# A change to a kernel

A Trainium2 kernel in raw Bass for eight cores. Each change is traced through the code before it is run; then its result is given, and at the end why.

## The inputs

The reference program's inputs, by name, type and shape, before any split over the cores:

~~~text
x: float32 [1, 2048, 256]
ctx_768: float32 [1, 1601, 192]
g_xattn: float32 [1]
g_ffn: float32 [1]
L0_xattn_Wq: float32 [256, 256]
L0_xattn_bq: float32 [256]
L0_xattn_Wk: float32 [192, 256]
L0_xattn_bk: float32 [256]
L0_xattn_Wv: float32 [192, 256]
L0_xattn_bv: float32 [256]
L0_xattn_Wo: float32 [256, 256]
L0_xattn_bo: float32 [256]
L0_ffn_router_W: float32 [2, 256, 6]
L0_ffn_router_b: float32 [2, 6]
L0_ffn_gate_bias: float32 [2, 6]
L0_ffn_exp_Wup: float32 [6, 256, 256]
L0_ffn_exp_bup: float32 [6, 256]
L0_ffn_exp_Wg: float32 [6, 256, 256]
L0_ffn_exp_bg: float32 [6, 256]
L0_ffn_exp_Wdown: float32 [6, 256, 256]
L0_ffn_exp_bdown: float32 [6, 256]
L0_ffn_share_Wup: float32 [256, 512]
L0_ffn_share_bup: float32 [512]
L0_ffn_share_Wg: float32 [256, 256]
L0_ffn_share_bg: float32 [256]
L0_ffn_share_Wdown: float32 [256, 256]
L0_ffn_share_bdown: float32 [256]
L0_ffn_norm_w: float32 [2, 256]
~~~

## The kernel

This version passes the check below. Parts that the changes do not touch are left out, as marked.

~~~python
from contextlib import ExitStack
import numpy as np
import concourse.bass as bass
from concourse import mybir
F32 = mybir.dt.float32
F32R = mybir.dt.float32r
ALU = mybir.AluOpType
ACT = mybir.ActivationFunctionType
AX = mybir.AxisListType
CORES = 8
P = 128
D = 256
C = D // P
NTOK = 2048
TOK = NTOK // CORES
TILES = TOK // P
DC = 192
DR = DC - P
KEYS = 1601
KPAD = KEYS + 1
KB = (KEYS + P - 1) // P
YN_HALF = (range(0, 7), range(7, KB))
SW = KEYS // 4
SB = [(0, SW), (SW, 2 * SW), (2 * SW, 3 * SW), (3 * SW, KPAD)]
TGRP = [range(0, 2), range(2, 6), range(6, 10), range(10, KB)]
NE = 6
ROUNDS = 2
UNITS = 2 + NE
SHARED = (1, 2)
DOWNS = UNITS - 1
DCOUNT = DOWNS - 1 + TILES
SCALE = 1.0 / float(np.sqrt(D // 8))
LN_EPS = 1e-5
RMS_EPS = 1e-6
A, B, E, A_LO = 0, 1, 2, 3
Y, YB, Y_LO, YE = 0, 1, 2, 3
PASSES = ((A, Y), (A_LO, Y), (A, Y_LO), (B, YB), (E, YE))
ONE_HI, ONE_LO = 64, 96
HI, LO = 0, 1
SUM_COL = DC
WQ = 0
WK = WQ + C * D
WV = WK + C * 3 * P
WO = WV + C * D
WA = WO + C * D
WARM = 2 * P
ATT_PARTS = (slice(WQ, WK), slice(WK, WV), slice(WV, WO), slice(WO, WA))
MAT = C * D
WMATS = [3, 4] + [3] * (NE - 1)
WSETS = len(WMATS)
LATE_SETS = (5, 6)
SPLIT_ORDER = [(0, 0), (1, 0), (0, 1), (1, 1), (1, 2), (2, 0), (3, 0), (2, 1), (0, 2), (4, 0), (3, 1), (1, 3),
               (5, 0), (4, 1), (2, 2), (6, 0), (5, 1), (3, 2), (6, 1), (4, 2), (5, 2), (6, 2)]
BEFORE_NORM = 6
BQ = 0
BU = BQ + C
BG = BU + C * UNITS
NCOL = BG + C * UNITS
R_RB = 0
R_GB = R_RB + NE * ROUNDS
R_G = R_GB + NE * ROUNDS
NROW = R_G + 2
W_HI, W_LO, W_HI2 = 0, 32, 64
TWO_HI, TWO_LO = 31, 96
LN_BANKS, Q_BANKS, Z_BANKS, VO_BANK = (0, 3), (1, 2), (0, 3, 1), 7
SCORE = ((4, 5, 6, 7), (0, 1, 2, 3))
U_BANK, UT_BANK, OUT_BANK = (4, 7), 5, (6, 4)
H_BANKS, G_BANKS, D_BANKS, R_BANK = (0, 1, 2), (3, 4), (5, 6), 7
XS_BANKS = (D_BANKS[0], G_BANKS[1])
WARM_START, WARM_GAP, WARM_NORM = 20, 3, 16
def weight_set(k):
    return k if k < SHARED[1] else k - 1
def up_mat(k):
    return 1 if k == SHARED[1] else 0
def gate_mat(k):
    return 2 if k in SHARED else 1
def down_mat(k):
    return 3 if k in SHARED else 2
def down_index(r, k):
    return DOWNS * r + (0 if k == 0 else k - 1)
def expert(k):
    return 0 if k == 0 else k - len(SHARED)
def late_unit(k):
    return 0 if k == 3 else k - 2
def wait(eng, sem, value):
    if value > 0:
        eng.wait_ge(sem, value)
def build(nc, x, ctxT, ctx, w_att, b_o, w_ffn, cols, rows, w_router, b_down, norm_rows, out):
    with ExitStack() as stack:
        place = [(nc.sbuf_base + 31) // 32 * 32]
        def at(name, shape, dt, offset):
            return nc.alloc_sbuf_tensor_at(name, shape, dt, offset=offset)
        def sb(name, shape, dt=F32):
            size = 4 * int(np.prod(shape[1:]))
            t = at(name, shape, dt, place[0])
            place[0] += (size + 31) // 32 * 32
            return t
        def sem(name):
            return stack.enter_context(nc.semaphore(name))
# ... lines 100 to 104 left out
        tri = sb("tri", [P, NE, NE])
        tanh_g = sb("tanh_g", [P, 2])
# ... lines 107 to 114 left out
        rsum = sb("rsum", [P, TILES])
        rsum2 = sb("rsum2", [P, TILES])
        rinv = sb("rinv", [P, TILES])
        scale_out = sb("scale_out", [P, TILES])
        bmax = sb("bmax", [P, TILES, 4])
        rmax = sb("rmax", [P, TILES])
        negm = sb("negm", [P, TILES])
        bn6 = sb("bn6", [P, 2, TILES, 6])
        mv = sb("mv", [P, 2, TILES, 2])
        var = sb("var", [P, 2, TILES])
        rstd = sb("rstd", [P, 2, TILES])
        sums = sb("sums", [P, TILES])
        root = sb("root", [P, TILES])
        rt_g = sb("rt_g", [P, TILES, NE])
        rt_b = sb("rt_b", [P, TILES, NE])
        rt_gt = sb("rt_gt", [P, TILES, NE, NE])
        rt_eq = sb("rt_eq", [P, TILES, NE, NE])
        rt_c = sb("rt_c", [P, TILES, NE])
        rt_s = sb("rt_s", [P, TILES])
        rt_w = sb("rt_w", [P, TILES, NE])
        rt_n = sb("rt_n", [P, TILES, NE])
        rt_wf = sb("rt_wf", [P, TILES, NE])
        x_in = sb("x_in", [P, TILES, D])
        u_low = at("u_low", [P, TILES, D], F32, place[0])
        x2 = sb("x2", [P, TILES, D])
        state = sb("state", [P, TILES, D])
# ... lines 141 to 159 left out
        def place_set(s):
            w_hi[s] = sb(f"w_hi{s}", [P, WMATS[s] * MAT], F32R)
            w_raw[s] = at(f"w_raw{s}", [P, WMATS[s] * MAT], F32, place[0])
            w_lo[s] = sb(f"w_lo{s}", [P, WMATS[s] * MAT], F32R)
# ... lines 164 to 184 left out
        as0 = sb("as0", [P, C, TOK])
        a_hi = sb("a_hi", [P, 3, C, TOK], F32R)
        a_lo = sb("a_lo", [P, 3, C, TOK], F32R)
        acc = sb("acc", [P, TILES, D + 1])
        sq = sb("sq", [P, TILES, D + 1])
        wT = sb("wT", [P, TOK], F32R)
        assert place[0] <= end, (place[0], end)
        assert end <= nc.sbuf_usable_end, (end, nc.sbuf_usable_end)
        ps = stack.enter_context(nc.psum_tensor("ps", [P, 8, 512], F32))
        ld_cols, ld_rows, ld_norm, ld_bo, ld_small = (sem(n) for n in (
            "ld_cols", "ld_rows", "ld_norm", "ld_bo", "ld_small"))
        ld_x = [sem(f"ld_x{t}") for t in range(TILES)]
        ld_wa = [sem(f"ld_wa{n}") for n in range(len(ATT_PARTS))]
        ld_y = [sem(f"ld_y{b}") for b in range(len(SB))]
        ld_yn = [sem(f"ld_yn{h}") for h in range(2)]
        ld_w = [sem(f"ld_w{s}") for s in range(WSETS)]
        out_done = sem("out_done")
        zeroed, ident_done, warm_done, pads_done, tri_done, half_done, one_rows, twos, small_hi, small_lo = (sem(n) for n in (
            "zeroed", "ident_done", "warm_done", "pads_done", "tri_done", "half_done", "one_rows", "twos", "small_hi", "small_lo"))
# ... lines 204 to 207 left out
        w_split_hi = [sem(f"w_split_hi{s}") for s in range(WSETS)]
        w_split_lo = [sem(f"w_split_lo{s}") for s in range(WSETS)]
        tanh_done = sem("tanh_done")
        ln_st, ln_ag, ln_var, ln_rs, ln_done, lnT_mm, lnT_hi, lnT_lo = (sem(n) for n in (
            "ln_st", "ln_ag", "ln_var", "ln_rs", "ln_done", "lnT_mm", "lnT_hi", "lnT_lo"))
        q_mm, q_act, q_dve, z_mm, z_act, z_dve = (sem(n) for n in ("q_mm", "q_act", "q_dve", "z_mm", "z_act", "z_dve"))
        wvo_mm, wvo_sum, wvo_act, wvo_dve = (sem(n) for n in ("wvo_mm", "wvo_sum", "wvo_act", "wvo_dve"))
        s_mm, s_max, s_max4, s_neg, s_exp = (sem(n) for n in ("s_mm", "s_max", "s_max4", "s_neg", "s_exp"))
        t_mm, t_act, t_dve = (sem(n) for n in ("t_mm", "t_act", "t_dve"))
        sum_done, inv_done, gate_done, u_part, u_mm, u_dve, uT_mm, uT_act, uT_dve, o_mm, o_x2 = (sem(n) for n in (
            "sum_done", "inv_done", "gate_done", "u_part", "u_mm", "u_dve", "uT_mm", "uT_act", "uT_dve", "o_mm", "o_x2"))
        xT_mm, xs_act, xs_dve = (sem(n) for n in ("xT_mm", "xs_act", "xs_dve"))
        h_mm, h_act, h_dve, g_mm, g_act, a_mul, a_sum, a_act, a_dve, a_pool, d_mm = (sem(n) for n in (
            "h_mm", "h_act", "h_dve", "g_mm", "g_act", "a_mul", "a_sum", "a_act", "a_dve", "a_pool", "d_mm"))
        y_dve = [sem(f"y_dve{t}") for t in range(TILES)]
        r_mm, r_chain, r_tanh, r_sig, r_ready, wT_mm, wT_act = (sem(n) for n in (
            "r_mm", "r_chain", "r_tanh", "r_sig", "r_ready", "wT_mm", "wT_act"))
        eps_done, sq_act, ms_pool, y_norm, e_w, f_dve = (sem(n) for n in (
            "eps_done", "sq_act", "ms_pool", "y_norm", "e_w", "f_dve"))
        def f(ap):
            return ap.bitcast(F32)
        def mat(m):
            return slice(m * MAT, m * MAT + MAT)
        def yn_half(v, h):
            return v[:, YN_HALF[h][0]:YN_HALF[h][-1] + 1, :]
        def turned(t):
            return ps[:, XS_BANKS[t], 0:D].rearrange("p (c n) -> p c n", c=C)
        def down_place(r, k, t):
            if k == UNITS - 1:
                return (H_BANKS[(UNITS * r + k - 1) % 3], G_BANKS[0])[t], 0
            return D_BANKS[down_index(r, k) % 2], t * D
        block = stack.enter_context(nc.Block())
        @block.sync
        def _(sp):
            for t in range(TILES):
# ... lines 243 to 251 left out
            for h in range(2):
                sp.dma_start(yn_half(yn_raw[:, :, LO, :], h), yn_half(ctx, h)).then_inc(ld_yn[h], 16)
            sp.dma_start(rowp[:], rows.broadcast_to([P, NROW])).then_inc(ld_rows, 16)
            sp.dma_start(w_raw[0][:], w_ffn[:, 0:WMATS[0] * MAT]).then_inc(ld_w[0], 16)
            sp.dma_start(wr_raw[:], w_router).then_inc(ld_small, 16)
# ... lines 257 to 261 left out
            for s in range(1, WSETS):
                if s == LATE_SETS[0]:
                    sp.wait_ge(s_mm, TILES * len(SB))
                sp.dma_start(w_raw[s][:], w_ffn[:, first:first + WMATS[s] * MAT]).then_inc(ld_w[s], 16)
                first += WMATS[s] * MAT
                if s == 1:
                    sp.dma_start(w_rows[:], norm_rows.broadcast_to([P, ROUNDS * D])).then_inc(ld_norm, 16)
            ot = out.rearrange("(t p) d -> p t d", p=P)
            for t in range(TILES):
                sp.wait_ge(f_dve, t + 1)
                sp.dma_start(ot[:, t, :], x2[:, t, :]).then_inc(out_done, 16)
            sp.wait_ge(out_done, 16 * TILES)
        @block.gpsimd
        def _(pool):
# ... lines 276 to 288 left out
            def ln_root(n, t):
                pool.wait_ge(ln_var, TILES * n + t + 1)
                nc.gpsimd.tensor_tensor(rstd[:, n, t:t + 1], var[:, n, t:t + 1], half[:], ALU.pow).then_inc(ln_rs, 1)
            for t in range(TILES):
                ln_root(0, t)
# ... lines 294 to 306 left out
            nc.gpsimd.memset(u32[:], 0.0).then_inc(zeroed, 1)
            nc.gpsimd.memset(tri[:], 0.0).then_inc(zeroed, 1)
            nc.gpsimd.memset(wp[:], 0.0).then_inc(zeroed, 1)
            pool.wait_ge(zeroed, 6)
# ... lines 311 to 327 left out
            def set_low(s, m):
                pool.wait_ge(w_split_hi[s], m + 1)
                nc.gpsimd.tensor_tensor(w_lo[s][:, mat(m)], w_raw[s][:, mat(m)], f(w_hi[s][:, mat(m)]),
                                        ALU.subtract).then_inc(w_split_lo[s], 1)
# ... lines 332 to 339 left out
            def norm_root(r, t):
                pool.wait_ge(sq_act, TILES * r + t + 1)
                nc.gpsimd.tensor_tensor(root[:, t:t + 1], sums[:, t:t + 1], half[:], ALU.pow).then_inc(ms_pool, 1)
# ... lines 343 to 351 left out
        def _(act):
            def weights_high(n):
                act.wait_ge(ld_wa[n], 16)
                nc.scalar.copy(wa_hi[:, ATT_PARTS[n]], wa_raw[:, ATT_PARTS[n]]).then_inc(wa_split_hi[n], 1)
            def context_high(b):
                lo, hi = SB[b]
                act.wait_ge(ld_y[b], 16)
                nc.scalar.copy(yk[:, Y:YB + 1, lo:hi], y_raw[:, :, lo:hi]).then_inc(y_hi, 1)
            def rows_high(h):
                act.wait_ge(ld_yn[h], 16)
                nc.scalar.copy(yn_half(yn[:, :, HI, :], h), yn_half(yn_raw[:, :, LO, :], h)).then_inc(yn_split_hi, 1)
            def set_high(s, m):
                act.wait_ge(ld_w[s], 16)
                nc.scalar.copy(w_hi[s][:, mat(m)], w_raw[s][:, mat(m)]).then_inc(w_split_hi[s], 1)
            weights_high(0)
            weights_high(2)
            weights_high(3)
            for c in range(C):
                act.wait_ge(lnT_mm, c + 1)
                nc.scalar.copy(xT_hi[:, c, :], ps[:, LN_BANKS[c], 0:TOK]).then_inc(lnT_hi, 1)
            weights_high(1)
            act.wait_ge(ld_cols, 16)
            for c in range(C):
                act.wait_ge(q_mm, c + 1)
                nc.scalar.activation(q_hi[:, c, :], ps[:, Q_BANKS[c], 0:TOK], ACT.Identity,
                                     bias=colp[:, BQ + c:BQ + c + 1]).then_inc(q_act, 1)
            context_high(0)
            context_high(1)
            for part in (A, B, E):
                act.wait_ge(z_mm, part + 1)
                nc.scalar.copy(zt[:, part, :], ps[:, Z_BANKS[part], 0:TOK]).then_inc(z_act, 1)
            context_high(2)
            context_high(3)
            rows_high(0)
            rows_high(1)
            act.wait_ge(ld_rows, 16)
            nc.scalar.activation(tanh_g[:], rowp[:, R_G:R_G + 2], ACT.Tanh).then_inc(tanh_done, 1)
            def exponent(t):
                act.wait_ge(s_neg, t + 1)
                first = SCORE[t][0]
                nc.scalar.activation(prob[t][:, 0:3 * SW].rearrange("p (b n) -> p b n", b=3), ps[:, first:first + 3, 0:SW],
                                     ACT.Exp, bias=negm[:, t:t + 1], scale=SCALE,
                                     accum_out=rsum[:, t:t + 1]).then_inc(s_exp, 1)
                nc.scalar.activation(prob[t][:, 3 * SW:KEYS], ps[:, first + 3, 0:KEYS - 3 * SW], ACT.Exp,
                                     bias=negm[:, t:t + 1], scale=SCALE,
                                     accum_out=rsum2[:, t:t + 1]).then_inc(s_exp, 1)
            def probs_high(t, i):
                n, k0 = len(TGRP[i]) * P, TGRP[i][0] * P
                act.wait_ge(t_mm, 4 * t + i + 1)
                nc.scalar.copy(pT_hi[t][:, k0:k0 + n], ps[:, SCORE[t][i], 0:n]).then_inc(t_act, 1)
            def values_high(t):
                act.wait_ge(uT_mm, t + 1)
                nc.scalar.copy(uT_hi[:, t], ps[:, UT_BANK, t * D:t * D + D].rearrange("p (c n) -> p c n", c=C)).then_inc(uT_act, 1)
            def sets_high(first, end):
                for s, m in SPLIT_ORDER[first:end]:
                    set_high(s, m)
            exponent(0)
            act.wait_ge(wvo_sum, 1)
            nc.scalar.copy(wvo_hi[:], vo[:].rearrange("p (c n) -> p c n", c=C)).then_inc(wvo_act, 1)
            for i in range(4):
                probs_high(0, i)
# ... lines 413 to 419 left out
            sets_high(2, 3)
            act.wait_ge(half_done, 1)
            nc.scalar.activation(warm[:], half[:], ACT.Silu)
            sets_high(3, 5)
            values_high(1)
            sets_high(5, 11)
            def input_high(r, t):
                act.wait_ge(xT_mm, TILES * r + t + 1)
                nc.scalar.copy(xT_hi[:, :, t * P:t * P + P], turned(t)).then_inc(xs_act, 1)
            def after_up(r, k):
                n = UNITS * r + k
                wait(act, g_mm, n - 1)
                act.wait_ge(h_mm, n + 1)
                for c in range(C):
                    nc.scalar.activation(h_hi[:, n % 2, c, :], ps[:, H_BANKS[n % 3], c * TOK:c * TOK + TOK], ACT.Identity,
                                         bias=colp[:, BU + C * k + c:BU + C * k + c + 1]).then_inc(h_act, 1)
            def after_gate(r, k):
                n = UNITS * r + k
                wait(act, a_mul, C * (n - 1))
                act.wait_ge(g_mm, n + 1)
                for c in range(C):
                    nc.scalar.activation(sg[:, n % 2, c, :], ps[:, G_BANKS[n % 2], c * TOK:c * TOK + TOK], ACT.Silu,
                                         bias=colp[:, BG + C * k + c:BG + C * k + c + 1]).then_inc(g_act, 1)
            def activated_high(r, k):
                n, m = UNITS * r + k, down_index(r, k)
                if m >= 3:
                    round_, unit = divmod(m - 3, DOWNS)
                    act.wait_ge(d_mm, DCOUNT * round_ + unit + 1 + (TILES - 1 if unit == DOWNS - 1 else 0))
                if k == UNITS - 1:
                    for c in range(C):
                        act.wait_ge(a_mul, C * n + c + 1)
                        nc.scalar.copy(a_hi[:, m % 3, c], aa[:, m % 2, c]).then_inc(a_act, 1)
                else:
                    if k == SHARED[1]:
                        act.wait_ge(a_sum, r + 1)
                    else:
                        act.wait_ge(a_mul, C * n + C)
                    nc.scalar.copy(a_hi[:, m % 3], aa[:, m % 2]).then_inc(a_act, C)
            def squares(r, t):
                act.wait_ge(eps_done, 1)
                act.wait_ge(y_dve[t], DOWNS * (r + 1))
                nc.scalar.activation(sq[:, t, :], acc[:, t, :], ACT.Square, scale=1.0 / float(np.sqrt(D)), accum_out=sums[:, t:t + 1]).then_inc(sq_act, 1)
            LATER = [14, 15, 17, 18, 19, 20, 21, 22, 22]
            for r in range(ROUNDS):
                for t in range(TILES):
                    input_high(r, t)
                if r == 0:
                    sets_high(11, 13)
                after_up(r, 0)
                if r == 0:
                    sets_high(13, 14)
                for k in range(UNITS):
                    if k == 4:
                        act.wait_ge(wT_mm, r + 1)
                        nc.scalar.copy(wT[:], ps[:, R_BANK, 0:TOK]).then_inc(wT_act, 1)
                    if k < UNITS - 1:
                        after_up(r, k + 1)
                    if k == SHARED[1]:
                        activated_high(r, 0)
                    after_gate(r, k)
                    if k == 1:
                        act.wait_ge(r_sig, r + 1)
                        nc.scalar.activation(rt_w[:], rt_w[:], ACT.Tanh, scale=0.5).then_inc(r_tanh, 1)
                    if k == 3:
                        activated_high(r, SHARED[1])
# ... lines 485 to 491 left out
        def _(dve):
            nc.vector.memset(f(warm_rows[:]), 1.0).then_inc(warm_done, 1)
            for t in range(TILES):
                dve.wait_ge(ld_x[t], 16)
                nc.vector.bn_stats(bn6[:, 0, t, :], x_in[:, t, :]).then_inc(ln_st, 1)
                dve.wait_ge(ln_st, t + 1)
                nc.vector.bn_aggr(mv[:, 0, t, :], bn6[:, 0, t, :]).then_inc(ln_ag, 1)
                dve.wait_ge(ln_ag, t + 1)
                nc.vector.tensor_scalar(var[:, 0, t:t + 1], mv[:, 0, t, 1:2], LN_EPS, None, ALU.add).then_inc(ln_var, 1)
            def weights_low(n):
                dve.wait_ge(wa_split_hi[n], 1)
                nc.vector.tensor_tensor(wa_lo[:, ATT_PARTS[n]], wa_raw[:, ATT_PARTS[n]], f(wa_hi[:, ATT_PARTS[n]]),
                                        ALU.subtract).then_inc(wa_split_lo[n], 1)
            def context_low(b):
                lo, hi = SB[b]
                dve.wait_ge(y_hi, b + 1)
                nc.vector.tensor_tensor(yk[:, Y_LO, lo:hi], y_raw[:, 0, lo:hi], f(yk[:, Y, lo:hi]), ALU.subtract).then_inc(y_lo, 1)
            for t in range(TILES):
                dve.wait_ge(ln_rs, t + 1)
                nc.vector.tensor_scalar(ln_xn[:, t, :], x_in[:, t, :], mv[:, 0, t, 0:1], rstd[:, 0, t:t + 1],
                                        ALU.subtract, ALU.mult).then_inc(ln_done, 1)
            weights_low(0)
            weights_low(2)
# ... lines 515 to 520 left out
            for c in range(C):
                dve.wait_ge(q_act, c + 1)
                nc.vector.scalar_tensor_tensor(out=q_lo[:, c, :], in0=ps[:, Q_BANKS[c], 0:TOK],
                                               scalar=colp[:, BQ + c:BQ + c + 1], in1=f(q_hi[:, c, :]),
                                               op0=ALU.add, op1=ALU.subtract).then_inc(q_dve, 1)
            dve.wait_ge(wvo_mm, 1)
            dve.wait_ge(ld_bo, 16)
            nc.vector.tensor_tensor(vo[:], ps[:, VO_BANK, :], bo_rows[:], ALU.add).then_inc(wvo_sum, 1)
            context_low(0)
            dve.wait_ge(z_act, 1)
            nc.vector.tensor_tensor(zt[:, A_LO, :], ps[:, Z_BANKS[A], 0:TOK], f(zt[:, A, :]), ALU.subtract).then_inc(z_dve, 1)
            for part, rows_ in ((B, slice(DR, P)), (E, slice(ONE_LO, ONE_LO + 1))):
                dve.wait_ge(z_act, part + 1)
                nc.vector.tensor_tensor(zt[rows_, part, :], ps[rows_, Z_BANKS[part], 0:TOK], f(zt[rows_, part, :]),
                                        ALU.subtract).then_inc(z_dve, 1)
                if part == B:
                    context_low(1)
            def bank_max(t, b):
                lo, hi = SB[b]
                dve.wait_ge(s_mm, 4 * t + b + 1)
                nc.vector.tensor_reduce(bmax[:, t, b:b + 1], ps[:, SCORE[t][b], 0:min(hi, KEYS) - lo], AX.X,
                                        ALU.max).then_inc(s_max, 1)
            def neg_max(t):
                dve.wait_ge(s_max, 4 * t + 4)
                nc.vector.tensor_reduce(rmax[:, t:t + 1], bmax[:, t, :], AX.X, ALU.max).then_inc(s_max4, 1)
                dve.wait_ge(s_max4, t + 1)
                nc.vector.tensor_scalar(negm[:, t:t + 1], rmax[:, t:t + 1], -SCALE, None, ALU.mult).then_inc(s_neg, 1)
            def probs_low(t, i):
                n, k0 = len(TGRP[i]) * P, TGRP[i][0] * P
                dve.wait_ge(t_act, 4 * t + i + 1)
                nc.vector.tensor_tensor(pT_lo[t][:, k0:k0 + n], ps[:, SCORE[t][i], 0:n], f(pT_hi[t][:, k0:k0 + n]),
                                        ALU.subtract).then_inc(t_dve, 1)
            def inverse(t):
                one = slice(t, t + 1)
                total = u32[:, t, SUM_COL:SUM_COL + 1]
                dve.wait_ge(s_exp, 2 * t + 2)
                if t == 0:
                    dve.wait_ge(zeroed, 6)
                    dve.wait_ge(tanh_done, 1)
                nc.vector.tensor_tensor(total, rsum[:, one], rsum2[:, one], ALU.add).then_inc(sum_done, 1)
                dve.wait_ge(sum_done, t + 1)
                nc.vector.reciprocal(rinv[:, one], total).then_inc(inv_done, 1)
                dve.wait_ge(inv_done, t + 1)
                nc.vector.tensor_tensor(scale_out[:, one], rinv[:, one], tanh_g[:, 0:1], ALU.mult).then_inc(gate_done, 1)
            def values(t):
                dve.wait_ge(u_mm, t + 1)
                nc.vector.tensor_copy(u_low[:, t, 0:DC], ps[:, U_BANK[t], DC:2 * DC]).then_inc(u_part, 1)
                dve.wait_ge(u_part, t + 1)
                nc.vector.tensor_tensor(u32[:, t, 0:DC], ps[:, U_BANK[t], 0:DC], u_low[:, t, 0:DC], ALU.add).then_inc(u_dve, 1)
            def values_low(t):
                dve.wait_ge(uT_act, t + 1)
                nc.vector.tensor_tensor(uT_lo[:, t], ps[:, UT_BANK, t * D:t * D + D].rearrange("p (c n) -> p c n", c=C),
                                        f(uT_hi[:, t]), ALU.subtract).then_inc(uT_dve, 1)
            def residual(t):
                dve.wait_ge(o_mm, t + 1)
                dve.wait_ge(gate_done, t + 1)
                nc.vector.scalar_tensor_tensor(out=x2[:, t, :], in0=ps[:, OUT_BANK[t], 0:D], scalar=scale_out[:, t:t + 1],
                                               in1=x_in[:, t, :], op0=ALU.mult, op1=ALU.add).then_inc(o_x2, 1)
                dve.wait_ge(o_x2, t + 1)
                nc.vector.bn_stats(bn6[:, 1, t, :], x2[:, t, :]).then_inc(ln_st, 1)
            def variance(t):
                dve.wait_ge(ln_st, TILES + t + 1)
                nc.vector.bn_aggr(mv[:, 1, t, :], bn6[:, 1, t, :]).then_inc(ln_ag, 1)
                dve.wait_ge(ln_ag, TILES + t + 1)
                nc.vector.tensor_scalar(var[:, 1, t:t + 1], mv[:, 1, t, 1:2], LN_EPS, None, ALU.add).then_inc(ln_var, 1)
            def normed(t):
                dve.wait_ge(ln_rs, TILES + t + 1)
                nc.vector.tensor_scalar(state[:, t, :], x2[:, t, :], mv[:, 1, t, 0:1], rstd[:, 1, t:t + 1],
                                        ALU.subtract, ALU.mult).then_inc(ln_done, 1)
            def rows_low():
                dve.wait_ge(yn_split_hi, 1)
                nc.vector.tensor_tensor(yn_half(yn[:, :, LO, :], 0), yn_half(yn_raw[:, :, LO, :], 0), f(yn_half(yn[:, :, HI, :], 0)),
                                        ALU.subtract).then_inc(yn_split_lo[0], 1)
            context_low(2)
            bank_max(0, 0)
            context_low(3)
            for b in range(1, 4):
# ... lines 598 to 626 left out
            def input_low(r, t):
                dve.wait_ge(xs_act, TILES * r + t + 1)
                nc.vector.tensor_tensor(xT_lo[:, :, t * P:t * P + P], turned(t), f(xT_hi[:, :, t * P:t * P + P]),
                                        ALU.subtract).then_inc(xs_dve, 1)
            def h_low(r, k):
                n = UNITS * r + k
                dve.wait_ge(h_act, C * n + C)
                for c in range(C):
                    nc.vector.scalar_tensor_tensor(out=h_lo[:, n % 2, c, :], in0=ps[:, H_BANKS[n % 3], c * TOK:c * TOK + TOK],
                                                   scalar=colp[:, BU + C * k + c:BU + C * k + c + 1],
                                                   in1=f(h_hi[:, n % 2, c, :]), op0=ALU.add, op1=ALU.subtract).then_inc(h_dve, 1)
            def activated(r, k):
                n, m = UNITS * r + k, down_index(r, k)
                if k != SHARED[0]:
                    wait(dve, a_dve, C * (m - 1))
                for c in range(C):
                    dve.wait_ge(g_act, C * n + c + 1)
                    dst = as0[:, c, :] if k == SHARED[0] else aa[:, m % 2, c, :]
                    nc.vector.scalar_tensor_tensor(out=dst, in0=ps[:, H_BANKS[n % 3], c * TOK:c * TOK + TOK],
                                                   scalar=colp[:, BU + C * k + c:BU + C * k + c + 1],
                                                   in1=sg[:, n % 2, c, :], op0=ALU.add, op1=ALU.mult).then_inc(a_mul, 1)
            def shared_sum(r):
                dve.wait_ge(a_mul, C * (UNITS * r + SHARED[1]) + C)
                m = down_index(r, SHARED[1])
                nc.vector.tensor_tensor(aa[:, m % 2], aa[:, m % 2], as0[:], ALU.add).then_inc(a_sum, 1)
            def activated_low(r, k):
                m = down_index(r, k)
                chunks = slice(1, C) if k == UNITS - 1 else slice(0, C)
                dve.wait_ge(a_act, C * m + C)
                nc.vector.tensor_tensor(a_lo[:, m % 3, chunks], aa[:, m % 2, chunks], f(a_hi[:, m % 3, chunks]),
                                        ALU.subtract).then_inc(a_dve, C)
            CHAIN = 12
            def link(instruction, r, step):
                instruction.then_inc(r_chain, 1)
                dve.wait_ge(r_chain, CHAIN * r + step)
            def selected(r):
                def per_tile(first):
                    return rowp[:, first + r * NE:first + r * NE + NE].unsqueeze(1).broadcast_to([P, TILES, NE])
                if r == 0:
                    dve.wait_ge(ld_rows, 16)
                    dve.wait_ge(tri_done, 1)
                dve.wait_ge(r_mm, TILES * (r + 1))
                gates = ps[:, R_BANK, 0:TILES * P].rearrange("p (t n) -> p t n", t=TILES)
                link(nc.vector.tensor_tensor(rt_g[:], gates[:, :, 0:NE], per_tile(R_RB), ALU.add), r, 1)
                link(nc.vector.tensor_tensor(rt_g[:], gates[:, :, NE:2 * NE], rt_g[:], ALU.add), r, 2)
                link(nc.vector.tensor_tensor(rt_b[:], rt_g[:], per_tile(R_GB), ALU.add), r, 3)
                mine = rt_b[:].unsqueeze(3).broadcast_to([P, TILES, NE, NE])
                other = rt_b[:].unsqueeze(2).broadcast_to([P, TILES, NE, NE])
                nc.vector.tensor_tensor(rt_gt[:], other, mine, ALU.is_gt).then_inc(r_chain, 1)
                link(nc.vector.tensor_tensor(rt_eq[:], other, mine, ALU.is_equal), r, 5)
                link(nc.vector.tensor_tensor(rt_eq[:], rt_eq[:], tri[:].unsqueeze(1).broadcast_to([P, TILES, NE, NE]), ALU.mult), r, 6)
            def gate_difference(r):
                link(nc.vector.tensor_tensor(rt_gt[:], rt_gt[:], rt_eq[:], ALU.add), r, 7)
                link(nc.vector.tensor_reduce(rt_n[:], rt_gt[:], AX.X, ALU.add), r, 8)
                link(nc.vector.scalar_tensor_tensor(out=rt_w[:], in0=rt_n[:], scalar=2.0, in1=rt_g[:],
                                                    op0=ALU.is_lt, op1=ALU.mult), r, 9)
                link(nc.vector.tensor_reduce(rt_s[:], rt_w[:], AX.X, ALU.add), r, 10)
                nc.vector.scalar_tensor_tensor(out=rt_w[:], in0=rt_g[:], scalar=2.0,
                                               in1=rt_s[:].unsqueeze(2).broadcast_to([P, TILES, NE]),
                                               op0=ALU.mult, op1=ALU.subtract).then_inc(r_sig, 1)
                nc.vector.tensor_scalar(rt_c[:], rt_n[:], 2.0, 0.5, ALU.is_lt, ALU.mult).then_inc(r_chain, 1)
            def route(r):
                dve.wait_ge(r_tanh, r + 1)
                dve.wait_ge(r_chain, CHAIN * r + CHAIN - 1)
                for t in range(TILES):
                    wait(dve, y_dve[t], DOWNS * r)
                nc.vector.scalar_tensor_tensor(out=rt_wf[:], in0=rt_w[:], scalar=1.0, in1=rt_c[:],
                                               op0=ALU.add, op1=ALU.mult).then_inc(r_chain, 1)
                dve.wait_ge(r_chain, CHAIN * r + CHAIN)
                if r == 0:
                    dve.wait_ge(twos, 2)
                both = wp[:].rearrange("p t (h n) -> p t h n", n=W_HI2)[:, :, :, W_HI:W_HI + NE]
                nc.vector.tensor_copy(both.bitcast(F32R), rt_wf[:].unsqueeze(2).broadcast_to([P, TILES, 2, NE])).then_inc(r_ready, 1)
                dve.wait_ge(r_ready, 2 * r + 1)
                nc.vector.tensor_tensor(wp[:, :, W_LO:W_LO + NE], rt_wf[:], wp[:, :, W_HI:W_HI + NE], ALU.subtract).then_inc(r_ready, 1)
            def accumulate(r, k, tiles=range(TILES)):
                m = down_index(r, k)
                if k == 0:
                    dve.wait_ge(ln_done if r == 0 else y_norm, 2 * TILES if r == 0 else TILES * r)
                    dve.wait_ge(r_chain, CHAIN * r + CHAIN)
                for t in tiles:
                    if k == UNITS - 1:
# ... lines 709 to 716 left out
                    if k == SHARED[1]:
                        nc.vector.tensor_tensor(acc[:, t, 0:D], part, acc[:, t, 0:D], ALU.add).then_inc(y_dve[t], 1)
                    else:
                        nc.vector.scalar_tensor_tensor(out=acc[:, t, 0:D], in0=part, scalar=rt_wf[:, t, expert(k):expert(k) + 1],
                                                       in1=before[:, t, 0:D], op0=ALU.mult, op1=ALU.add).then_inc(y_dve[t], 1)
            for r in range(ROUNDS):
                for t in range(TILES):
# ... lines 724 to 751 left out
                if r < ROUNDS - 1:
                    for t in range(TILES):
                        dve.wait_ge(ms_pool, TILES * r + t + 1)
                        nc.vector.scalar_tensor_tensor(out=state[:, t, :], in0=acc[:, t, 0:D], scalar=root[:, t:t + 1],
                                                       in1=w_rows[:, r * D:r * D + D], op0=ALU.mult, op1=ALU.mult).then_inc(y_norm, 1)
            last = ROUNDS - 1
            for t in range(TILES):
                dve.wait_ge(y_dve[t], DOWNS * ROUNDS)
                nc.vector.scalar_tensor_tensor(out=state[:, t, :], in0=acc[:, t, 0:D], scalar=tanh_g[:, 1:2],
                                               in1=w_rows[:, last * D:last * D + D], op0=ALU.mult, op1=ALU.mult).then_inc(e_w, 1)
            for t in range(TILES):
                dve.wait_ge(ms_pool, TILES * last + t + 1)
# ... lines 764 to 767 left out
        def _(pe):
            def passes(dst, pairs, start=False, stop=False):
                for i, (left, right) in enumerate(pairs):
                    last = nc.tensor.matmul(dst, left, right, start=(start and i == 0), stop=(stop and i == len(pairs) - 1))
                return last
            def with_moving_high(terms):
                return [pair for wh, wl, vh, vl in terms for pair in ((wh, vh), (wl, vh))]
            def with_moving_low(terms):
                return [(wh, vl) for wh, wl, vh, vl in terms]
            def with_stationary_high(terms):
                return [pair for wh, wl, vh, vl in terms for pair in ((wh, vh), (wh, vl))]
            def with_stationary_low(terms):
                return [(wl, vh) for wh, wl, vh, vl in terms]
            def halves(start, n):
                return wa_hi[:, start:start + n], wa_lo[:, start:start + n]
            def keep_warm(n, bank):
                for _ in range(n):
                    nc.tensor.matmul(ps[:, bank, 0:WARM], warm_rows[:, 0:P], warm_rows[:], start=True, stop=True)
# ... lines 786 to 810 left out
            for part in (A, B, E):
# ... lines 812 to 814 left out
                pe.wait_ge(q_dve, C)
                passes(ps[:, Z_BANKS[part], 0:TOK], with_moving_low(terms), stop=True).then_inc(z_mm, 1)
            def scores(t, b, which):
                lo, hi = SB[b]
# ... lines 819 to 847 left out
            def prob_transposes(t):
                pe.wait_ge(pads_done, TILES)
                pe.wait_ge(s_exp, 2 * t + 2)
                for i, group in enumerate(TGRP):
                    for n, kb in enumerate(group):
                        m = nc.tensor.transpose(ps[:, SCORE[t][i], n * P:n * P + P], prob[t][:, kb * P:kb * P + P], ident[:])
                    m.then_inc(t_mm, 1)
            def value_product(t, i):
# ... lines 856 to 869 left out
                if i == len(TGRP) - 1:
                    m.then_inc(u_mm, 1)
            def value_transposes(t):
                pe.wait_ge(u_dve, t + 1)
                if t == 0:
                    pe.wait_ge(t_dve, 2)
                for c in range(C):
                    m = nc.tensor.transpose(ps[:, UT_BANK, t * D + c * P:t * D + c * P + P], u32[:, t, c * P:c * P + P], ident[:])
                m.then_inc(uT_mm, 1)
            def attention_out(t):
                pe.wait_ge(uT_act, t + 1)
                if t == 0:
                    pe.wait_ge(wvo_dve, 1)
                    pe.wait_ge(t_dve, 3)
                terms = [(uT_hi[:, t, c, :], uT_lo[:, t, c, :], wvo_hi[:, c, :], wvo_lo[:, c, :]) for c in range(C)]
                passes(ps[:, OUT_BANK[t], 0:D], with_stationary_high(terms), start=True)
                pe.wait_ge(uT_dve, t + 1)
                passes(ps[:, OUT_BANK[t], 0:D], with_stationary_low(terms), stop=True).then_inc(o_mm, 1)
            def input_transposes(r, t):
                if r == 0:
                    pe.wait_ge(ln_done, TILES + t + 1)
                    pe.wait_ge(t_dve, 4 * t + 4)
                else:
                    pe.wait_ge(y_norm, TILES * (r - 1) + t + 1)
                for c in range(C):
                    m = nc.tensor.transpose(ps[:, XS_BANKS[t], c * P:c * P + P], state[:, t, c * P:c * P + P], ident[:])
                m.then_inc(xT_mm, 1)
# ... lines 897 to 911 left out
            def w(s, m, c, e):
                start = (m * C + c) * D + e * P
                return w_hi[s][:, start:start + P], w_lo[s][:, start:start + P]
            def up(r, k):
# ... lines 916 to 923 left out
                for e in range(C):
# ... lines 925 to 927 left out
                    if k == 0:
                        pe.wait_ge(xs_dve, TILES * (r + 1))
                    m = passes(dst, with_moving_low(terms), stop=True)
                m.then_inc(h_mm, 1)
            def gate(r, k):
                n, s = UNITS * r + k, weight_set(k)
                if r == 0:
                    pe.wait_ge(w_split_lo[s], gate_mat(k) + 1)
                wait(pe, g_act, C * (n - 1))
                for e in range(C):
                    dst = ps[:, G_BANKS[n % 2], e * TOK:e * TOK + TOK]
                    terms = [w(s, gate_mat(k), c, e) + (h_hi[:, n % 2, c, :], h_lo[:, n % 2, c, :]) for c in range(C)]
                    pe.wait_ge(h_act, C * n + C)
                    passes(dst, with_moving_high(terms), start=True)
                    pe.wait_ge(h_dve, C * n + C)
                    m = passes(dst, with_moving_low(terms), stop=True)
                m.then_inc(g_mm, 1)
            def down(r, k):
                m, s = down_index(r, k), weight_set(k)
# ... lines 947 to 952 left out
                for t in range(TILES):
# ... lines 954 to 970 left out
                    if t == TILES - 1 or k == UNITS - 1:
                        i.then_inc(d_mm, 1)
            def gates(t):
                return ps[:, R_BANK, t * P:t * P + 2 * NE]
            def gates_of_high(r, t):
                pe.wait_ge(xs_act, TILES * r + t + 1)
                if r == 0:
                    pe.wait_ge(small_lo, 1)
                else:
                    pe.wait_ge(wT_act, r)
                for c in range(C):
                    nc.tensor.matmul(gates(t), xT_hi[:, c, t * P:t * P + P], wr[:, r, c, :, :].rearrange("p h e -> p (h e)"),
                                     start=(c == 0), stop=False)
            def gates_of_low(r, t):
                pe.wait_ge(xs_dve, TILES * r + t + 1)
                for c in range(C):
                    m = nc.tensor.matmul(gates(t)[:, 0:NE], xT_lo[:, c, t * P:t * P + P], wr[:, r, c, HI, :],
                                         start=False, stop=(c == C - 1))
                m.then_inc(r_mm, 1)
            def router_weights(r):
                pe.wait_ge(r_ready, 2 * (r + 1))
                for t in range(TILES):
                    m = nc.tensor.transpose(ps[:, R_BANK, t * P:t * P + P], wp[:, t, :], ident[:])
                m.then_inc(wT_mm, 1)
# ... lines 995 to 1014 left out
def kernel(**inputs):
# ... lines 1016 to 1018 left out
    def rows_by_partition(w):
        k = w.shape[0] // P
        return w.reshape(k, P, w.shape[1]).transpose(1, 0, 2).reshape(P, k * w.shape[1])
    def columns(v):
        return v.reshape(-1, C, P).transpose(2, 0, 1).reshape(P, -1)
# ... lines 1024 to 1056 left out
    args = [nc.dram_tensor(k, v.shape, mybir.dt.from_np(v.dtype), kind="ExternalInput").ap() for k, v in in_maps[0].items()]
    o = nc.dram_tensor("out", (TOK, D), F32, kind="ExternalOutput").ap()
# ... lines 1059 to 1062 left out
~~~

## The check

Each version is built for the chip and then run in the instruction-level simulator with its race detector on. The run must end, and the outputs must be finite and agree with the reference within bounds. A version can fail by a data race, a semaphore race, a deadlock, NaN or inf, wrong values, a read of memory that it has not written, or a refusal by the build. The simulator fills memory that was never written with NaN and refuses most reads of bytes that still belong to an earlier tile. The race detector takes semaphore waits and drains, with what follows from them, as order. Queue order serves between TensorE's matmuls and transposes, except in the row-tile case below; on another engine it does not order a compute instruction's write after an earlier compute instruction's read, whatever the distance. It also counts as data races, when nothing orders them, two engines on one PSUM bank and 32-partition quadrant, reads included; two matmuls from different row tiles of one tiling mode into one bank and quadrant; and two Pool instructions in which different Q7 cores both read or both write the same 16 partitions, the cores being counted from each operand's start partition. A wait on an engine's compute instruction covers its earlier compute instructions. Most reads of SBUF or PSUM bytes last written under another tensor's name are refused, padding included.

## Change 1, to the kernel above

~~~diff
--- before.py
+++ after.py
@@ -127,7 +127,6 @@
         root = sb("root", [P, TILES])
         rt_g = sb("rt_g", [P, TILES, NE])
         rt_b = sb("rt_b", [P, TILES, NE])
-        rt_gt = sb("rt_gt", [P, TILES, NE, NE])
         rt_eq = sb("rt_eq", [P, TILES, NE, NE])
         rt_c = sb("rt_c", [P, TILES, NE])
         rt_s = sb("rt_s", [P, TILES])
@@ -191,6 +190,14 @@
         assert place[0] <= end, (place[0], end)
         assert end <= nc.sbuf_usable_end, (end, nc.sbuf_usable_end)
         ps = stack.enter_context(nc.psum_tensor("ps", [P, 8, 512], F32))
+        def router_part(first, square=False):
+            n = TILES * NE * (NE if square else 1)
+            part = ps[:, R_BANK, TOK + first:TOK + first + n]
+            if square:
+                return part.rearrange("p (t a b) -> p t a b", t=TILES, a=NE)
+            return part.rearrange("p (t a) -> p t a", t=TILES)
+        g_ps, b_ps = (router_part(TILES * NE * i) for i in range(2))
+        gt_ps, eq_ps = (router_part(TILES * NE * (2 + NE * i), True) for i in range(2))
         ld_cols, ld_rows, ld_norm, ld_bo, ld_small = (sem(n) for n in (
             "ld_cols", "ld_rows", "ld_norm", "ld_bo", "ld_small"))
         ld_x = [sem(f"ld_x{t}") for t in range(TILES)]
@@ -214,8 +221,8 @@
         wvo_mm, wvo_sum, wvo_act, wvo_dve = (sem(n) for n in ("wvo_mm", "wvo_sum", "wvo_act", "wvo_dve"))
         s_mm, s_max, s_max4, s_neg, s_exp = (sem(n) for n in ("s_mm", "s_max", "s_max4", "s_neg", "s_exp"))
         t_mm, t_act, t_dve = (sem(n) for n in ("t_mm", "t_act", "t_dve"))
-        sum_done, inv_done, gate_done, u_part, u_mm, u_dve, uT_mm, uT_act, uT_dve, o_mm, o_x2 = (sem(n) for n in (
-            "sum_done", "inv_done", "gate_done", "u_part", "u_mm", "u_dve", "uT_mm", "uT_act", "uT_dve", "o_mm", "o_x2"))
+        sum_done, inv_done, gate_done, u_part, u_mm, u_dve, uT_mm, uT_act, uT_dve, o_mm, o_x2, x2_kept = (sem(n) for n in (
+            "sum_done", "inv_done", "gate_done", "u_part", "u_mm", "u_dve", "uT_mm", "uT_act", "uT_dve", "o_mm", "o_x2", "x2_kept"))
         xT_mm, xs_act, xs_dve = (sem(n) for n in ("xT_mm", "xs_act", "xs_dve"))
         h_mm, h_act, h_dve, g_mm, g_act, a_mul, a_sum, a_act, a_dve, a_pool, d_mm = (sem(n) for n in (
             "h_mm", "h_act", "h_dve", "g_mm", "g_act", "a_mul", "a_sum", "a_act", "a_dve", "a_pool", "d_mm"))
@@ -230,6 +237,8 @@
             return slice(m * MAT, m * MAT + MAT)
         def yn_half(v, h):
             return v[:, YN_HALF[h][0]:YN_HALF[h][-1] + 1, :]
+        def attended(t):
+            return ps[:, OUT_BANK[t], TOK:TOK + D]
         def turned(t):
             return ps[:, XS_BANKS[t], 0:D].rearrange("p (c n) -> p c n", c=C)
         def down_place(r, k, t):
@@ -426,6 +435,9 @@
             def input_high(r, t):
                 act.wait_ge(xT_mm, TILES * r + t + 1)
                 nc.scalar.copy(xT_hi[:, :, t * P:t * P + P], turned(t)).then_inc(xs_act, 1)
+            def keep_attended(t):
+                act.wait_ge(o_x2, t + 1)
+                nc.scalar.copy(x2[:, t, :], attended(t)).then_inc(x2_kept, 1)
             def after_up(r, k):
                 n = UNITS * r + k
                 wait(act, g_mm, n - 1)
@@ -464,6 +476,8 @@
                 for t in range(TILES):
                     input_high(r, t)
                 if r == 0:
+                    for t in range(TILES):
+                        keep_attended(t)
                     sets_high(11, 13)
                 after_up(r, 0)
                 if r == 0:
@@ -557,11 +571,11 @@
                 if t == 0:
                     dve.wait_ge(zeroed, 6)
                     dve.wait_ge(tanh_done, 1)
-                nc.vector.tensor_tensor(total, rsum[:, one], rsum2[:, one], ALU.add).then_inc(sum_done, 1)
+                nc.vector.tensor_scalar(total, rsum[:, one], rsum2[:, one], None, ALU.add).then_inc(sum_done, 1)
                 dve.wait_ge(sum_done, t + 1)
                 nc.vector.reciprocal(rinv[:, one], total).then_inc(inv_done, 1)
                 dve.wait_ge(inv_done, t + 1)
-                nc.vector.tensor_tensor(scale_out[:, one], rinv[:, one], tanh_g[:, 0:1], ALU.mult).then_inc(gate_done, 1)
+                nc.vector.tensor_scalar(scale_out[:, one], rinv[:, one], tanh_g[:, 0:1], None, ALU.mult).then_inc(gate_done, 1)
             def values(t):
                 dve.wait_ge(u_mm, t + 1)
                 nc.vector.tensor_copy(u_low[:, t, 0:DC], ps[:, U_BANK[t], DC:2 * DC]).then_inc(u_part, 1)
@@ -574,10 +588,10 @@
             def residual(t):
                 dve.wait_ge(o_mm, t + 1)
                 dve.wait_ge(gate_done, t + 1)
-                nc.vector.scalar_tensor_tensor(out=x2[:, t, :], in0=ps[:, OUT_BANK[t], 0:D], scalar=scale_out[:, t:t + 1],
+                nc.vector.scalar_tensor_tensor(out=attended(t), in0=attended(t), scalar=scale_out[:, t:t + 1],
                                                in1=x_in[:, t, :], op0=ALU.mult, op1=ALU.add).then_inc(o_x2, 1)
                 dve.wait_ge(o_x2, t + 1)
-                nc.vector.bn_stats(bn6[:, 1, t, :], x2[:, t, :]).then_inc(ln_st, 1)
+                nc.vector.bn_stats(bn6[:, 1, t, :], attended(t)).then_inc(ln_st, 1)
             def variance(t):
                 dve.wait_ge(ln_st, TILES + t + 1)
                 nc.vector.bn_aggr(mv[:, 1, t, :], bn6[:, 1, t, :]).then_inc(ln_ag, 1)
@@ -585,7 +599,7 @@
                 nc.vector.tensor_scalar(var[:, 1, t:t + 1], mv[:, 1, t, 1:2], LN_EPS, None, ALU.add).then_inc(ln_var, 1)
             def normed(t):
                 dve.wait_ge(ln_rs, TILES + t + 1)
-                nc.vector.tensor_scalar(state[:, t, :], x2[:, t, :], mv[:, 1, t, 0:1], rstd[:, 1, t:t + 1],
+                nc.vector.tensor_scalar(state[:, t, :], attended(t), mv[:, 1, t, 0:1], rstd[:, 1, t:t + 1],
                                         ALU.subtract, ALU.mult).then_inc(ln_done, 1)
             def rows_low():
                 dve.wait_ge(yn_split_hi, 1)
@@ -655,7 +669,7 @@
                 dve.wait_ge(a_act, C * m + C)
                 nc.vector.tensor_tensor(a_lo[:, m % 3, chunks], aa[:, m % 2, chunks], f(a_hi[:, m % 3, chunks]),
                                         ALU.subtract).then_inc(a_dve, C)
-            CHAIN = 12
+            CHAIN = 13
             def link(instruction, r, step):
                 instruction.then_inc(r_chain, 1)
                 dve.wait_ge(r_chain, CHAIN * r + step)
@@ -668,20 +682,21 @@
                 dve.wait_ge(r_mm, TILES * (r + 1))
                 gates = ps[:, R_BANK, 0:TILES * P].rearrange("p (t n) -> p t n", t=TILES)
                 link(nc.vector.tensor_tensor(rt_g[:], gates[:, :, 0:NE], per_tile(R_RB), ALU.add), r, 1)
-                link(nc.vector.tensor_tensor(rt_g[:], gates[:, :, NE:2 * NE], rt_g[:], ALU.add), r, 2)
-                link(nc.vector.tensor_tensor(rt_b[:], rt_g[:], per_tile(R_GB), ALU.add), r, 3)
-                mine = rt_b[:].unsqueeze(3).broadcast_to([P, TILES, NE, NE])
+                link(nc.vector.tensor_tensor(g_ps, gates[:, :, NE:2 * NE], rt_g[:], ALU.add), r, 2)
+                nc.vector.tensor_tensor(b_ps, g_ps, per_tile(R_GB), ALU.add).then_inc(r_chain, 1)
+                link(nc.vector.tensor_tensor(rt_b[:], g_ps, per_tile(R_GB), ALU.add), r, 4)
+                mine = b_ps.unsqueeze(3).broadcast_to([P, TILES, NE, NE])
                 other = rt_b[:].unsqueeze(2).broadcast_to([P, TILES, NE, NE])
-                nc.vector.tensor_tensor(rt_gt[:], other, mine, ALU.is_gt).then_inc(r_chain, 1)
-                link(nc.vector.tensor_tensor(rt_eq[:], other, mine, ALU.is_equal), r, 5)
-                link(nc.vector.tensor_tensor(rt_eq[:], rt_eq[:], tri[:].unsqueeze(1).broadcast_to([P, TILES, NE, NE]), ALU.mult), r, 6)
+                nc.vector.tensor_tensor(gt_ps, other, mine, ALU.is_gt).then_inc(r_chain, 1)
+                link(nc.vector.tensor_tensor(eq_ps, other, mine, ALU.is_equal), r, 6)
+                link(nc.vector.tensor_tensor(rt_eq[:], eq_ps, tri[:].unsqueeze(1).broadcast_to([P, TILES, NE, NE]), ALU.mult), r, 7)
             def gate_difference(r):
-                link(nc.vector.tensor_tensor(rt_gt[:], rt_gt[:], rt_eq[:], ALU.add), r, 7)
-                link(nc.vector.tensor_reduce(rt_n[:], rt_gt[:], AX.X, ALU.add), r, 8)
-                link(nc.vector.scalar_tensor_tensor(out=rt_w[:], in0=rt_n[:], scalar=2.0, in1=rt_g[:],
-                                                    op0=ALU.is_lt, op1=ALU.mult), r, 9)
-                link(nc.vector.tensor_reduce(rt_s[:], rt_w[:], AX.X, ALU.add), r, 10)
-                nc.vector.scalar_tensor_tensor(out=rt_w[:], in0=rt_g[:], scalar=2.0,
+                link(nc.vector.tensor_tensor(rt_eq[:], gt_ps, rt_eq[:], ALU.add), r, 8)
+                link(nc.vector.tensor_reduce(rt_n[:], rt_eq[:], AX.X, ALU.add), r, 9)
+                link(nc.vector.scalar_tensor_tensor(out=rt_w[:], in0=rt_n[:], scalar=2.0, in1=g_ps,
+                                                    op0=ALU.is_lt, op1=ALU.mult), r, 10)
+                link(nc.vector.tensor_reduce(rt_s[:], rt_w[:], AX.X, ALU.add), r, 11)
+                nc.vector.scalar_tensor_tensor(out=rt_w[:], in0=g_ps, scalar=2.0,
                                                in1=rt_s[:].unsqueeze(2).broadcast_to([P, TILES, NE]),
                                                op0=ALU.mult, op1=ALU.subtract).then_inc(r_sig, 1)
                 nc.vector.tensor_scalar(rt_c[:], rt_n[:], 2.0, 0.5, ALU.is_lt, ALU.mult).then_inc(r_chain, 1)
@@ -882,9 +897,9 @@
                     pe.wait_ge(wvo_dve, 1)
                     pe.wait_ge(t_dve, 3)
                 terms = [(uT_hi[:, t, c, :], uT_lo[:, t, c, :], wvo_hi[:, c, :], wvo_lo[:, c, :]) for c in range(C)]
-                passes(ps[:, OUT_BANK[t], 0:D], with_stationary_high(terms), start=True)
+                passes(attended(t), with_stationary_high(terms), start=True)
                 pe.wait_ge(uT_dve, t + 1)
-                passes(ps[:, OUT_BANK[t], 0:D], with_stationary_low(terms), stop=True).then_inc(o_mm, 1)
+                passes(attended(t), with_stationary_low(terms), stop=True).then_inc(o_mm, 1)
             def input_transposes(r, t):
                 if r == 0:
                     pe.wait_ge(ln_done, TILES + t + 1)
@@ -934,6 +949,8 @@
                 if r == 0:
                     pe.wait_ge(w_split_lo[s], gate_mat(k) + 1)
                 wait(pe, g_act, C * (n - 1))
+                if n == 1:
+                    pe.wait_ge(x2_kept, TILES)
                 for e in range(C):
                     dst = ps[:, G_BANKS[n % 2], e * TOK:e * TOK + TOK]
                     terms = [w(s, gate_mat(k), c, e) + (h_hi[:, n % 2, c, :], h_lo[:, n % 2, c, :]) for c in range(C)]
~~~

### Trace

1. Inventory, in diff order.
- `rt_gt` (SBUF, 288 bytes per partition) goes. SBUF use shrinks.
- `router_part`, `g_ps`, `b_ps`, `gt_ps`, `eq_ps`: views of `R_BANK` (7) from column 256.
- New semaphore `x2_kept`.
- `attended(t)`: bank 6 (t=0) or 4 (t=1), columns 256 to 511.
- `keep_attended(t)`: ACT copies `attended(t)` into `x2`, called after both `input_high(0, t)`.
- `inverse`: two `tensor_tensor` become `tensor_scalar` with pointer scalars.
- `residual`, `normed`: `x2` becomes `attended(t)`.
- `CHAIN` 12 to 13; the router chain uses the PSUM views.
- `attention_out`: destination columns move by 256.
- `gate`: `x2_kept` wait at n == 1.

2. Do the router views fit in the bank? TILES = 2, NE = 6, TOK = 256. `g_ps` is 256..267 and `b_ps` 268..279. `gt_ps` has first = 12*2 + 12*6*0 = 24, hence 280..351. `eq_ps` has first = 12*8 = 96, hence 352..423. All end below 512, and the gates (t*128 to t*128+11) and wT (0..255) lie below 256. No overlap.

3. Is each router instruction legal? The Trainium skill's PSUM page allows a VectorE instruction one tensor input from PSUM. Step 2 has gates and `rt_g`; `b_ps` has `g_ps` and `rowp`; `gt_ps` and `eq_ps` have `rt_b` (SBUF) and `b_ps`; step 7 has `eq_ps` and `tri`; step 8 has `gt_ps` and `rt_eq`; step 10 has `rt_n` and `g_ps`; the last has `g_ps` and `rt_s`. One each, all fp32. Legal.

4. Do the chain values agree? Increments for r=0: rt_g 1, g_ps 2, b_ps 3, rt_b 4, gt_ps 5, eq_ps 6, rt_eq 7, then 8, 9, 10, 11, rt_c 12. `route` waits for `CHAIN * r + CHAIN - 1` = 12, increments to 13, and waits 13. For r=1 the first link waits 14 and the last is 26. `accumulate` waits `CHAIN * r + CHAIN` = 13 or 26, the total. The waits at 4 and 6 cover the unlinked writes at 3 and 5. The counts hold.

5. Does PE or ACT meet DVE in bank 7 while the chain runs? DVE starts after `r_mm` = 2(r+1). `router_weights` waits `r_ready` = 2(r+1), which follows the chain. ACT's `wT` copy waits `wT_mm`. Gates of r=1 wait `wT_act` = 1. The final read of `g_ps` increments `r_sig`, and `route` waits on `r_tanh`, which follows it. Among the printed bank 7 users this closes; the arguments of the `keep_warm` calls are left out.

6. `inverse`: `total` is `rsum` plus pointer `rsum2`. Both are written by ACT, covered by `dve.wait_ge(s_exp, 2 * t + 2)`. `tanh_g[:, 0:1]` is covered by the `tanh_done` wait at t == 0, and `rinv` by `inv_done`. All start at partition 0. Closed.

7. Who holds the bytes of `attended(t)` before the PE writes them? Bank 6 last held score and transposed group 2 of tile 0; `pe.wait_ge(t_dve, 3)` covers its reader. Bank 4 held `U_BANK[0]` columns 0..383, overlapping 256..383. `attention_out(1)` waits `uT_act` = 2, hence `uT_mm` = 2, hence `u_dve` = 2, which covers both reads in `values(0)`. `passes(..., start=True)` clears the bits and overwrites. The group is in one region and complete at `o_mm`.

8. `residual` reads and writes `attended(t)` in place, with PSUM in0 and SBUF in1: legal. `bn_stats` waits `o_x2`, and reads one PSUM input. `normed` is behind `ln_rs`, which follows `bn_stats` through `bn_aggr` and `ln_var`.

9. Can the transposes into bank 4 damage `attended(1)` before it is kept? `input_transposes(0, 1)` writes bank 4, columns 0..255 (`XS_BANKS` = (5, 4)). It waits `ln_done` = 4, so `normed(1)` has finished reading. A start flag clears written-bits, not data, and columns 256..511 are not written. The values survive. No collision with DVE there.

10. Next PE users of these banks. Gate n = 0 uses `G_BANKS[0]` = 3. Gate n = 1 uses bank 4, 0..511, and now waits `x2_kept` = 2. ACT reaches `keep_attended` before `after_up(0, 0)`, so that wait needs nothing later from the PE: no cycle. Down into bank 6 first comes at `down_index` = 1, k = 2, whose activations need gate 2, after gate 1 in any data order. The body of `down` is partly left out, but its data dependence suffices.

11. Is `x2` safe to write from ACT? `u_low` shares its address. Its last read increments `u_dve`; `o_mm` and `o_x2` come after it, and `keep_attended` waits `o_x2` and also follows `xT_mm` = 2. The final output lines are left out in part, but ACT's copies precede gate 1 through `x2_kept`, and all later DVE data descends from it.

12. Which engine shares bank 4 with the new ACT copy? ACT order for r = 0 is `input_high(0,0)` (bank 5, `xs_act` 1), `input_high(0,1)` (bank 4, `xs_act` 2), then `keep_attended(0)` (bank 6) and `keep_attended(1)` (bank 4, columns 256..511). The copy's only wait is `act.wait_ge(o_x2, t + 1)`, long satisfied. DVE, in `input_low(0, 1)`, waits `xs_act` >= 2 and reads `turned(1)`, bank 4, columns 0..255. Nothing makes ACT wait for `xs_dve`, and neither `input_low` nor any other printed DVE code waits on `x2_kept`, whose only printed wait is in the PE's `gate`. Both reads cover all 128 partitions.

13. Could another path order those two? For ACT after DVE: ACT's waits up to the copy are `xT_mm` = 2 and `o_x2`; neither follows `input_low(0,1)`, which itself needs `xs_act` = 2 from ACT. So the copy is certainly not ordered after it. For DVE after the copy: DVE would need a wait, direct or through another engine, on the copy's own increment or on that of a later ACT compute instruction. `up(0, 0)` needs `xs_dve` = 2 before `h_mm`, so `h_act` and everything later is excluded by circularity. Only `x2_kept` or a weight-split increment from `sets_high(11, 13)` is left. The DVE loop around `input_low` is left out, but the diff adds nothing to it; such a wait would have to be there already.

14. Bank 6 for comparison: `keep_attended(0)` follows `normed(0)` and `normed(1)` through `ln_done` = 4 and `xT_mm` = 2; no printed DVE access to bank 6 is near. Bank 4 is the one affected.

15. Weighing: values, counts, operands and PE waits hold. The ACT read of bank 4 in `keep_attended(1)` and the DVE read of bank 4 in `input_low(0, 1)` are both released by the end of `input_high(0, 1)`. The skill's PSUM page counts reads against reads in one bank and quadrant as a collision, even at disjoint columns, and the check counts it as a data race. `keep_attended(0)` in between only delays the copy; it gives no order. The forecast is a data race on PSUM bank 4; the reservation is a wait in the unseen DVE lines.

Verdict before the run: it fails with a data race (chance of passing: 8 in 100).

### Result

The version failed with a data race.

~~~text
PsumBankConflict: PSUM bank conflict (core 0): DVE READ(ps) and the earlier Activation READ(ps) both use PSUM bank 4, partitions 0-31, and nothing orders them: the earlier instruction is Activation instruction #49 and engine DVE is only synchronized with Activation instructions through #47.
Prior Instruction I-404 : ACT TensorCopy wait:S[o_x2]>=2 out=[dt.float32@x2_87_set+256:[[512, 128], [1, 256]]] in=[dt.float32@ps_set+2304:[[4096, 128], [1, 256]]]  update:S[x2_kept]++1
Current Instruction I-764 : DVE TensorTensor wait:S[xs_act]>=2 out=[dt.float32r@xT_lo_106_set+128:[[512, 128], [256, 2], [1, 128]]] in=[dt.float32@ps_set+2048:[[4096, 128], [1, 256]], dt.float32@xT_hi_105_set+128:[[512, 128], [256, 2], [1, 128]]] op=AluOpType.subtract  update:S[xs_dve]++1
~~~

## Trying a fix

Step 12 found this: Activation #49 (I-404) is `keep_attended(1)`, DVE I-764 is `input_low(0, 1)`, both reading bank 4. `S[xs_act]>=2` covers only #47. ACT must wait for `xs_dve` = 2, placed after `sets_high(11, 13)`, where `after_up(0, 0)` needs it anyway.

~~~diff
--- before.py
+++ after.py
@@ -477,7 +477,8 @@
                     input_high(r, t)
                 if r == 0:
+                    sets_high(11, 13)
+                    act.wait_ge(xs_dve, TILES)
                     for t in range(TILES):
                         keep_attended(t)
-                    sets_high(11, 13)
                 after_up(r, 0)
                 if r == 0:
~~~

`xs_dve` = 2 means both `input_low` reads are complete, so neither copy meets them. No cycle arises: `up(0, 0)` already needs that count before the `h_mm` that ACT awaits next, and `x2_kept` is needed only by gate 1. The count reaches 3 only in round 1, after this wait. The main risk is a hidden second fault: an unprinted `keep_warm` call into bank 7 during the longer router chain, or into bank 4 or 6 before the copies end. Chance of passing: 85 in 100.

The patched version passed the check.

The run confirms that the wait orders both reads of bank 4 and that the feared faults did not show; the patched version was not run on a chip. It cures the fault and keeps the whole change. "ACT must wait" is too strong: a DVE wait for `x2_kept` before `input_low(0, 1)` would order them too. The bank 6 copy gives up its possible overlap with `input_low`. Moving `sets_high(11, 13)` was not tested alone.

## Why change 1 failed

The deciding rule in the check is that two engines may not use one bank and quadrant when nothing orders them, reads included; the Trainium skill's PSUM page forbids such use at once. Before the change DVE's `residual` wrote `x2` into SBUF, so ACT did not read bank 4 again between `input_high(0, 1)` and its reads of gate 1's result. A chip can be harmed too: the page gives error 1004 and wrong data for such reads that overlap. Whether these two overlap in time was not run.

The trace in hindsight. Step 12 decided it by finding the two reads of bank 4 and the missing wait, and step 13 tested the other paths. The recount of the router columns and of the chain values in steps 2 and 4 agrees.

Step 13 left open a wait in the left-out DVE loop; the message settles that doubt, since it finds DVE synchronized with Activation only through #47. Steps 5, 10 and 11 also leaned on left-out lines: the `keep_warm` arguments, the body of `down` and the final output. The pass of the patched version shows no fault there in the simulator.

To carry over. When a value is parked in the free columns of a PSUM bank and read by a second engine, list every access of any engine to that bank in the same quadrants, reads at disjoint columns included, and, for each pair on different engines, find the wait or chain of waits that orders the two.
